# In-place state scan, four transpose slots, and a re-timed FFN epilogue in the fused SSM + ternary-FFN kernel

A Trainium2 kernel in raw Bass, reviewed for correctness before it was run.

## The reference

~~~python
import numpy as np
import jax
import jax.numpy as jnp
def _softmax(x, axis=-1):
    return jax.nn.softmax(x, axis=axis)
def _gelu(x):
    return jax.nn.gelu(x, approximate=True)
def _silu(x):
    return jax.nn.silu(x)
def _sigmoid(x):
    return jax.nn.sigmoid(x)
def _layernorm(x, axis=-1, eps=1e-05):
    m = jnp.mean(x, axis=axis, keepdims=True)
    v = jnp.var(x, axis=axis, keepdims=True)
    return (x - m) / jnp.sqrt(v + eps)
def _scatter_add(tgt, idx, src, axis=0):
    return tgt.at[idx].add(src)
def _segment_sum(src, seg, n):
    return jax.ops.segment_sum(src, seg, n)
kernel_name = 'mk_sandwich_d1_jaxref_r2_0fa37c'
def setup_inputs(seed: int=0):
    np.random.seed(seed)
    _w = jnp.asarray
    def _L0_attn_setup():
        import jax, jax.numpy as jnp
        import numpy as np
        from jax import lax
        D = 512
        K = 3
        LN_EPS = 1e-05
        def _dwconv(v, conv_w, conv_b):
            vt = jnp.transpose(v, (0, 2, 1))
            out = lax.conv_general_dilated(vt, conv_w, window_strides=(1,), padding=[(K // 2, K // 2)], dimension_numbers=('NCH', 'OIH', 'NCH'), feature_group_count=D)
            out = out + conv_b[None, :, None]
            return jnp.transpose(out, (0, 2, 1))
        key = jax.random.key(seed)
        ks = jax.random.split(key, 8)
        B, T = (8, 2048)
        x = jax.random.normal(ks[0], (B, T, D), dtype=jnp.float32)
        s = 1.0 / np.sqrt(D)
        in_proj_w = jax.random.uniform(ks[1], (D, 2 * D), jnp.float32, -s, s)
        in_proj_b = jax.random.uniform(ks[2], (2 * D,), jnp.float32, -s, s)
        conv_w = jax.random.uniform(ks[3], (D, 1, K), jnp.float32, -1.0 / np.sqrt(K), 1.0 / np.sqrt(K))
        conv_b = jax.random.uniform(ks[4], (D,), jnp.float32, -1.0 / np.sqrt(K), 1.0 / np.sqrt(K))
        logit_a = jnp.zeros((D,), jnp.float32)
        ssm_b = jnp.full((D,), 0.1, jnp.float32)
        ssm_c = jnp.ones((D,), jnp.float32)
        ssm_d = jnp.zeros((D,), jnp.float32)
        out_proj_w = jax.random.uniform(ks[5], (D, D), jnp.float32, -s, s)
        out_proj_b = jax.random.uniform(ks[6], (D,), jnp.float32, -s, s)
        ln_w = jnp.ones((D,), jnp.float32)
        ln_b = jnp.zeros((D,), jnp.float32)
        return {'x': x, 'in_proj_w': in_proj_w, 'in_proj_b': in_proj_b, 'conv_w': conv_w, 'conv_b': conv_b, 'logit_a': logit_a, 'ssm_b': ssm_b, 'ssm_c': ssm_c, 'ssm_d': ssm_d, 'out_proj_w': out_proj_w, 'out_proj_b': out_proj_b, 'ln_w': ln_w, 'ln_b': ln_b}
    _L0_attn_in = _L0_attn_setup()
    def _L0_ffn_setup():
        import jax, jax.numpy as jnp
        import numpy as np
        EMB = 512
        FF = 4 * EMB
        def _ternary(w):
            scale = jnp.maximum(jnp.mean(jnp.abs(w)), 1e-08)
            w_t = jnp.clip(jnp.round(w / scale), -1.0, 1.0)
            return w + jax.lax.stop_gradient(w_t - w)
        key = jax.random.key(seed)
        kx, k1, k2, kb1, kb2 = jax.random.split(key, 5)
        x = jax.random.normal(kx, (4, 1024, EMB), dtype=jnp.float32)
        lim1 = 1.0 / np.sqrt(EMB)
        lim2 = 1.0 / np.sqrt(FF)
        W1 = jax.random.uniform(k1, (FF, EMB), jnp.float32, -lim1, lim1)
        b1 = jax.random.uniform(kb1, (FF,), jnp.float32, -lim1, lim1)
        W2 = jax.random.uniform(k2, (EMB, FF), jnp.float32, -lim2, lim2)
        b2 = jax.random.uniform(kb2, (EMB,), jnp.float32, -lim2, lim2)
        return {'x': x, 'W1': W1, 'b1': b1, 'W2': W2, 'b2': b2}
    _L0_ffn_in = _L0_ffn_setup()
    _d = {'L0_attn_x': _L0_attn_in['x'], 'L0_attn_in_proj_w': _L0_attn_in['in_proj_w'], 'L0_attn_in_proj_b': _L0_attn_in['in_proj_b'], 'L0_attn_conv_w': _L0_attn_in['conv_w'], 'L0_attn_conv_b': _L0_attn_in['conv_b'], 'L0_attn_logit_a': _L0_attn_in['logit_a'], 'L0_attn_ssm_b': _L0_attn_in['ssm_b'], 'L0_attn_ssm_c': _L0_attn_in['ssm_c'], 'L0_attn_ssm_d': _L0_attn_in['ssm_d'], 'L0_attn_out_proj_w': _L0_attn_in['out_proj_w'], 'L0_attn_out_proj_b': _L0_attn_in['out_proj_b'], 'L0_attn_ln_w': _L0_attn_in['ln_w'], 'L0_attn_ln_b': _L0_attn_in['ln_b'], 'L0_ffn_W1': _L0_ffn_in['W1'], 'L0_ffn_b1': _L0_ffn_in['b1'], 'L0_ffn_W2': _L0_ffn_in['W2'], 'L0_ffn_b2': _L0_ffn_in['b2']}
    _x0 = _d['L0_attn_x']
    _d['L0_attn_x'] = jax.random.normal(jax.random.fold_in(jax.random.key(seed), 1), (1, 8192, 512), dtype=_x0.dtype)
    del _x0
    return _d
def reference(L0_attn_x, L0_attn_in_proj_w, L0_attn_in_proj_b, L0_attn_conv_w, L0_attn_conv_b, L0_attn_logit_a, L0_attn_ssm_b, L0_attn_ssm_c, L0_attn_ssm_d, L0_attn_out_proj_w, L0_attn_out_proj_b, L0_attn_ln_w, L0_attn_ln_b, L0_ffn_W1, L0_ffn_b1, L0_ffn_W2, L0_ffn_b2):
    def _L0_attn_ref(x, in_proj_w, in_proj_b, conv_w, conv_b, logit_a, ssm_b, ssm_c, ssm_d, out_proj_w, out_proj_b, ln_w, ln_b):
        import jax, jax.numpy as jnp
        import numpy as np
        from jax import lax
        D = 512
        K = 3
        LN_EPS = 1e-05
        def _dwconv(v, conv_w, conv_b):
            vt = jnp.transpose(v, (0, 2, 1))
            out = lax.conv_general_dilated(vt, conv_w, window_strides=(1,), padding=[(K // 2, K // 2)], dimension_numbers=('NCH', 'OIH', 'NCH'), feature_group_count=D)
            out = out + conv_b[None, :, None]
            return jnp.transpose(out, (0, 2, 1))
        B, T, _ = x.shape
        residual = x
        uv = x @ in_proj_w + in_proj_b
        u, v = (uv[..., :D], uv[..., D:])
        v = jax.nn.silu(v)
        v_local = _dwconv(v, conv_w, conv_b)
        a = jax.nn.sigmoid(logit_a).astype(v_local.dtype)
        def step(h, vt):
            h = a * h + ssm_b * vt
            return (h, ssm_c * h + ssm_d * vt)
        h0 = jnp.zeros((B, D), v_local.dtype)
        _, y_seq = lax.scan(step, h0, jnp.transpose(v_local, (1, 0, 2)))
        y_seq = jnp.transpose(y_seq, (1, 0, 2))
        out = u * jax.nn.silu(y_seq)
        out = out @ out_proj_w + out_proj_b
        h = out + residual
        mu = jnp.mean(h, axis=-1, keepdims=True)
        var = jnp.mean(jnp.square(h - mu), axis=-1, keepdims=True)
        return (h - mu) * lax.rsqrt(var + LN_EPS) * ln_w + ln_b
    def _L0_ffn_ref(x, W1, b1, W2, b2):
        import jax, jax.numpy as jnp
        import numpy as np
        EMB = 512
        FF = 4 * EMB
        def _ternary(w):
            scale = jnp.maximum(jnp.mean(jnp.abs(w)), 1e-08)
            w_t = jnp.clip(jnp.round(w / scale), -1.0, 1.0)
            return w + jax.lax.stop_gradient(w_t - w)
        h = jnp.einsum('bsd,fd->bsf', x, _ternary(W1)) + b1
        h = jax.nn.gelu(h, approximate=False)
        out = jnp.einsum('bsf,df->bsd', h, _ternary(W2)) + b2
        return out
    x = L0_attn_x
    x = x + _layernorm(_L0_attn_ref(_layernorm(x, axis=-1), L0_attn_in_proj_w, L0_attn_in_proj_b, L0_attn_conv_w, L0_attn_conv_b, L0_attn_logit_a, L0_attn_ssm_b, L0_attn_ssm_c, L0_attn_ssm_d, L0_attn_out_proj_w, L0_attn_out_proj_b, L0_attn_ln_w, L0_attn_ln_b), axis=-1)
    x = x + _layernorm(_L0_ffn_ref(_layernorm(x, axis=-1), L0_ffn_W1, L0_ffn_b1, L0_ffn_W2, L0_ffn_b2), axis=-1)
    return x
_drawn_inputs = setup_inputs
def setup_inputs(seed=0):
    import zlib
    import numpy as np
    out = dict(_drawn_inputs(seed))
    spreads = {'L0_attn_logit_a': (0.0, 0.8),
     'L0_attn_ssm_b': (0.10000000149011612, 0.6),
     'L0_attn_ssm_c': (1.0, 0.6),
     'L0_attn_ssm_d': (0.0, 0.8),
     'L0_attn_ln_w': (1.0, 0.2),
     'L0_attn_ln_b': (0.0, 0.1)}
    factors = {'L0_attn_in_proj_w': 8.0,
     'L0_attn_in_proj_b': 8.0,
     'L0_attn_conv_w': 8.0,
     'L0_attn_conv_b': 8.0,
     'L0_attn_out_proj_w': 8.0,
     'L0_attn_out_proj_b': 35.704,
     'L0_ffn_b1': 64.0,
     'L0_ffn_b2': 64.0}
    for name, (base, spread) in spreads.items():
        noise = np.random.default_rng([zlib.crc32(name.encode()), seed]).standard_normal(out[name].shape)
        drawn = base * np.exp(spread * noise) if base else spread * noise
        out[name] = jnp.asarray(drawn.astype(out[name].dtype))
    for name, factor in factors.items():
        out[name] = (out[name] * factor).astype(out[name].dtype)
    return out
~~~

## The kernel before

This version passed the check below.

Parts that the change does not touch are left out, as marked.

~~~python
from contextlib import ExitStack
import concourse.bass as bass
from concourse import mybir
P = 128
D = 512
TT = 512
NB = TT // P
KC = D // P
LAG = 3
X_SLOTS = 4
G_SLOTS = 3
H_SLOTS = 4
T_SLOTS = 2
EPS = 1e-5
ACT_SCALE = 2048.0
F32 = mybir.dt.float32
F32R = mybir.dt.float32r
F16 = mybir.dt.float16
U32 = mybir.dt.uint32
ALU = mybir.AluOpType
ACT = mybir.ActivationFunctionType
AX = mybir.AxisListType
BIN, CW, CB, LA, SB, SC, SD, B1 = 0, 8, 20, 24, 28, 32, 36, 40
NPAR = 56
A_SLOTS = 2 * NB
W_SLOTS = NB
AT_F_ADD, AT_F_STATS, AT_F_AGGR = 0.0, 0.8, 1.6
AT_F_NORM = (2.7, 3.3, 4.4, 5.0)
AT_PAIR = (2.2, 5.0)
AT_LN1 = 9.0
AT_NORMS, AT_NORMS_END = 7.7, 6.7
AT_T3_HI = (15.2, 15.6, 17.1, 17.3)
AT_T3_LO = (15.3, 15.7, 17.15, 17.35)
AT_T3_HI_END, AT_T3_LO_END = (14.15, 14.4, 15.3, 16.2), (14.17, 14.19, 15.4, 16.25)
AT_V = (8.9, 8.95, 16.3, 17.2)
AT_V_2 = (16.2, 16.3, 17.2, 17.3)
AT_FRONT_2, AT_T_LO_2 = (10.5, 11.5, 12.5, 13.5), (10.6, 11.6, 12.6, 13.6)
W_PAIRS, W_OUT, W_NORMS = 8, 12, 15
W_GPSIMD = (0, 1, 2, 3, 4, 5, 7, 13, *range(W_NORMS, 28, 2))
AT_W_PAIRS = (5.7, 6.5, 7.46, 7.48, 7.6, 7.7, 7.8, 7.9)
AT_SCALE_LAST = (10.3, 10.6, 11.3, 11.6)
AT_FRONT = (7.5, 7.6, 7.7, 7.8)
AT_T_LO = (7.55, 7.65, 7.75, 7.85)
ABS_AFTER_V = {(0, 0): range(0, 3), (0, 2): range(3, 6),
               (1, -1): range(6, 12), (1, 0): range(12, 14), (1, 1): range(14, 16)}
def at_w(i):
    if i < W_PAIRS:
        return AT_PAIR[0] + 1.5 + .45 * i
    if i < W_NORMS:
        return AT_NORMS + (-.1, 3.9, 6.9)[i - W_OUT]
    return .62 * (i - W_NORMS)
def run(items):
    for _, work in sorted(items, key=lambda item: item[0]):
        work()
def spread(at, step, works):
    return [(at + step * i, w) for i, w in enumerate(works)]
def build(nc, x, w_in, w_out, w1t, w2t, params, rows, out):
    T = x.shape[0]
    NT = T // TT
    FF = w1t.shape[1]
    FC = FF // P
    def half(n):
        return (9 if n is not None else 7) * FC // 16
    STEPS = range(-1, NT + 2)
    x_d = x.rearrange("(t j p) d -> t p j d", p=P, j=NB)
    out_d = out.rearrange("(t j p) d -> t j p d", p=P, j=NB)
    w_in_d = w_in.rearrange("(k p) n -> p k n", p=P)
    w_out_d = w_out.rearrange("(k p) n -> p k n", p=P)
    w1_d = w1t.rearrange("(k p) (q n) -> q k p n", p=P, n=512)
    w2_d = w2t.rearrange("(c p) n -> c p n", p=P)
    NQ = FF // 512
    BQ = 512 // P
    chunks = [w1_d[i // KC, i % KC] for i in range(KC * NQ)] + [w2_d[c] for c in range(FC)]
    NCH = len(chunks)
    with ExitStack() as ctx:
        def sb(name, shape, dt=F32):
            return ctx.enter_context(nc.sbuf_tensor(name, shape, dt))
        def sem(name):
            return ctx.enter_context(nc.semaphore(name))
        win_hi = sb("win_hi", [P, KC, 2 * D], F16)
        win_lo = sb("win_lo", [P, KC, 2 * D], F16)
        wo_hi = sb("wo_hi", [P, KC, D], F32R)
        wo_lo = sb("wo_lo", [P, KC, D], F32R)
        w1 = sb("w1", [P, KC, FF], F16)
        w2 = sb("w2", [P, FC, D], F16)
        row = sb("row", [P, 4, D])
        ob_row, lnw_row, lnb_row, b2_row = (row[:, i, :] for i in range(4))
        ident = sb("ident", [P, P])
        par = sb("par", [P, NPAR])
        xs = sb("xs", [P, X_SLOTS, NB, D])
        xn = sb("xn", [P, D])
        tp = sb("tp", [P, T_SLOTS, 2, D], F16)
        hb = sb("hb", [P, NB, D])
        x1T = sb("x1T", [P, 2, 2 * KC, TT], F16)
        x3T = sb("x3T", [P, 2 * KC, TT], F16)
        vb = sb("vb", [P, 2 * KC * (TT + 2)])
        v = vb[:, :].rearrange("p (s k t) -> p s k t", s=2, k=KC)
        wf = vb[:, 0:KC * 2 * D].rearrange("p (k n) -> p k n", k=KC)
        vl = sb("vl", [P, 2, TT])
        ss = sb("ss", [P, 2, TT])
        yb = sb("yb", [P, KC, TT])
        g_hi = sb("g_hi", [P, KC, TT], F32R)
        g_lo = sb("g_lo", [P, KC, TT], F32R)
        gg = sb("gg", [P, G_SLOTS, TT])
        wch = xs[:, X_SLOTS - 2:, :, :].rearrange("p s j d -> p (s j) d")
        h_hi = sb("h_hi", [P, H_SLOTS, TT], F16)
        h_lo = sb("h_lo", [P, H_SLOTS, TT], F16)
        bn = sb("bn", [P, 5, NB, 6])
        mv = sb("mv", [P, 5, NB, 2])
        ve = sb("ve", [P, 5, NB])
        rs1 = sb("rs1", [P, 4, NB])
        nm1 = sb("nm1", [P, 4, NB])
        rsc = sb("rsc", [P, 3, NB])
        c0 = sb("c0", [P, 4, NB])
        rs4 = sb("rs4", [P, NB])
        nm4 = sb("nm4", [P, NB])
        mhalf = sb("mhalf", [P, NB])
        carry = sb("carry", [P, KC])
        tmp4 = sb("tmp4", [P, 3, NB])
        ones = sb("ones", [P, P])
        wmax = sb("wmax", [P, 8])
        wrow = sb("wrow", [P, 4])
        sig = sb("sig", [P, 1])
        inv_sig = sb("inv_sig", [P, 1])
        bu_sig = sb("bu_sig", [P, KC])
        a_par = sb("a_par", [P, KC])
        cb_par = sb("cb_par", [P, KC])
        f_sc = sb("f_sc", [P, FC])
        f_inv = sb("f_inv", [P, FC])
        asum = sb("asum", [P, NCH])
        thr = sb("thr", [P, 4])
        thr_s = sb("thr_s", [P, 2])
        misc = [ctx.enter_context(nc.psum_tensor(f"misc{i}", [P, 512], F32)) for i in range(2)]
        f1b = [ctx.enter_context(nc.psum_tensor(f"f1b{i}", [P, 512], F32)) for i in range(2)]
        f2b = [ctx.enter_context(nc.psum_tensor(f"f2b{i}", [P, 512], F32)) for i in range(NB)]
# ... lines 136 to 151 left out
        xn_ok, x1_hi, x1_lo, v_mm, v_ok = sem("xn_ok"), sem("x1_hi"), sem("x1_lo"), sem("v_mm"), sem("v_ok")
        transposed = [sem(f"transposed{i}") for i in range(T_SLOTS)]
        left_ok, right_ok = sem("left_ok"), sem("right_ok")
        tap1, tap0, tap2, scan_ok, carry_ok, dv_ok, y_ok, sy_ok, u_mm, g_ok, ghi_ok, glo_ok = (
            sem("tap1"), sem("tap0"), sem("tap2"), sem("scan_ok"), sem("carry_ok"), sem("dv_ok"),
            sem("y_ok"), sem("sy_ok"), sem("u_mm"), sem("g_ok"), sem("ghi_ok"), sem("glo_ok"))
        res_ok, resb_ok, o_mm, h_ok, a1_ok, a2_ok, x1_ok, n3_ok, x3_hi, x3_lo = (
            sem("res_ok"), sem("resb_ok"), sem("o_mm"), sem("h_ok"), sem("a1_ok"), sem("a2_ok"),
# ... lines 160 to 167 left out
        for s in STEPS:
# ... lines 169 to 174 left out
            groups += us + os_ + vs
        misc_no = {g: i for i, g in enumerate(groups)}
        reader = {"u": g_ok, "v": v_ok, "o": h_ok}
        blocks = []
        for s in STEPS:
            _, c, n, _ = tiles(s)
            blocks += [("t1", n, j) for j in range(NB)] if n is not None else []
            blocks += [("t3", c, j) for j in range(NB)] if c is not None else []
        block_no = {b: i for i, b in enumerate(blocks)}
        def wait_transposed(eng, m):
            eng.wait_ge(transposed[m % T_SLOTS], 16 * (m // T_SLOTS + 1))
        def wait_tile(eng, kind, t):
            for j in range(NB - T_SLOTS, NB):
                wait_transposed(eng, block_no[kind, t, j])
        def bank(kind, t, i):
# ... lines 190 to 213 left out
        def _(sp):
# ... lines 215 to 241 left out
            def transpose(kind, t, j):
                if kind == "t1":
                    dst, split = x1T[:, t % 2], x1_lo
                    if t > 1 and j == 0:
                        sp.wait_ge(u_mm, KC * (t - 1))
                else:
                    dst, split = x3T_of(t), x3_lo
                    if t == NT - 2 and j == 0:
                        sp.wait_ge(u_mm, KC * (t + 1))
                    elif t > 0 and j == 0:
                        sp.wait_ge(f1_mm, FC * min(t, NT - 2))
                r = block_no[kind, t, j] % T_SLOTS
                sp.wait_ge(split, NB * t + j + 1)
                sp.dma_start_transpose(dst[:, :, j * P:(j + 1) * P],
                                       tp[:, r].rearrange("p h d -> p (h d)")).then_inc(transposed[r], 16)
            def transposes(kind, t):
# ... lines 258 to 270 left out
            sp.dma_start(yb[:, :, :], w_out_d).then_inc(wout_in, 16)
            for j, part in enumerate((range(8, 12), range(12, 14), range(14, 16), range(16, NCH))):
                transpose("t1", 1, j)
                for i in part:
# ... lines 275 to 279 left out
            for i in range(W_SLOTS, 2 * W_SLOTS):
                load_to_convert(i)
            for j, i in enumerate(range(2 * W_SLOTS, 2 * W_SLOTS + NB)):
                transpose("t1", 2, j)
                load_to_convert(i)
# ... lines 285 to 420 left out
        def _(ve_):
            chain = [0]
            def link(ins):
                ins.then_inc(prep, 1)
                chain[0] += 1
                ve_.wait_ge(prep, chain[0])
            def stats(ln, t, j, src):
                if t > 0:
                    ve_.wait_ge(mv_ok[ln], NB * (t - 1) + j + 1)
                ve_.bn_stats(raw_stats(ln)[:, j, :], src).then_inc(bn_ok[ln], 1)
            def aggr(ln, t, j):
                ve_.wait_ge(bn_ok[ln], NB * t + j + 1)
                if t > 0:
                    ve_.wait_ge(rs_ok[ln], t)
                ve_.bn_aggr(mean_var(ln)[:, j, :], raw_stats(ln)[:, j, :]).then_inc(mv_ok[ln], 1)
            def lo(t, j):
                i = FC * t + j
                ve_.wait_ge(hh_ok, i + 1)
                ve_.scalar_tensor_tensor(out=h_lo[:, i % H_SLOTS, :], in0=gg[:, i % G_SLOTS, :],
                                         scalar=f_sc[:, j:j + 1], in1=h_hi[:, i % H_SLOTS, :],
                                         op0=ALU.mult, op1=ALU.subtract).then_inc(hl_ok, 1)
            def f_add(e, j):
                if e == NT - 1:
                    ve_.wait_ge(f2_sum, j + 1)
                elif j == 0:
                    ve_.wait_ge(f2_mm, FC * (e + 1))
                if e + 1 < NT:
                    ve_.wait_ge(x3_lo, NB * (e + 1) + j + 1)
                else:
                    ve_.wait_ge(out_st[j], 16 * e)
                ve_.tensor_tensor(hb[:, j, :], f2b[j][:, :], b2_row, ALU.add).then_inc(f_ok, 1)
            def f_stats(e, j):
                ve_.wait_ge(f_ok, NB * e + j + 1)
                stats(4, e, j, hb[:, j, :])
            def epilogue(e):
                return (spread(AT_F_ADD, .2, [lambda j=j: f_add(e, j) for j in range(NB)])
                        + spread(AT_F_STATS, .2, [lambda j=j: f_stats(e, j) for j in range(NB)])
                        + spread(AT_F_AGGR, .05, [lambda j=j: aggr(4, e, j) for j in range(NB)]))
            def ln1(n, at=AT_LN1):
                def st(j):
                    if n == 0:
                        ve_.wait_ge(x0_in[j], 16)
                    elif j == 0:
                        ve_.wait_ge(x_in[n % X_SLOTS], 16 * (n // X_SLOTS + (1 if n % X_SLOTS else 0)))
                    stats(0, n, j, xs[:, n % X_SLOTS, j, :])
                return (spread(at, .01, [lambda j=j: st(j) for j in range(NB)])
                        + spread(at + .04, .001, [lambda j=j: aggr(0, n, j) for j in range(NB)]))
            def conv_scan(c):
                def taps(b, first):
                    i = KC * c + b
                    if first:
                        ve_.wait_ge(tap1, i + 1)
                        if b == 0:
                            ve_.wait_ge(left_ok, c + 1)
                            ve_.wait_ge(right_ok, c + 1)
                        src, w, done = v[:, c % 2, b, 0:TT], par[:, CW + b:CW + b + 1], tap0
                    else:
                        ve_.wait_ge(tap0, i + 1)
                        src, w, done = v[:, c % 2, b, 2:TT + 2], par[:, CW + 8 + b:CW + 9 + b], tap2
                    dst = vl[:, i % 2, :]
                    ve_.scalar_tensor_tensor(out=dst, in0=src, scalar=w, in1=dst,
                                             op0=ALU.mult, op1=ALU.add).then_inc(done, 1)
                def scan(b):
                    i = KC * c + b
                    ve_.wait_ge(tap2, i + 1)
                    if i >= 2:
                        ve_.wait_ge(y_ok, i - 1)
                        ve_.wait_ge(carry_ok, i - 1)
                    if c > 0:
                        ve_.wait_ge(carry_ok, i - KC + 1)
                    ve_.tensor_tensor_scan(out=ss[:, i % 2, :], data0=a_par[:, b:b + 1].to_broadcast([P, TT]),
                                           data1=vl[:, i % 2, :],
                                           initial=carry[:, b:b + 1] if c > 0 else 0.0,
                                           op0=ALU.mult, op1=ALU.add).then_inc(scan_ok, 1)
                def y(b):
                    i = KC * c + b
                    ve_.wait_ge(scan_ok, i + 1)
                    ve_.wait_ge(dv_ok, i + 1)
                    dst = yb[:, b, :]
                    ve_.scalar_tensor_tensor(out=dst, in0=ss[:, i % 2, :], scalar=cb_par[:, b:b + 1], in1=dst,
                                             op0=ALU.mult, op1=ALU.add).then_inc(y_ok, 1)
                items = []
                for b, at in zip(range(0, KC, 2), AT_PAIR):
                    items += spread(at, .2, [lambda b=b: taps(b, True), lambda b=b: taps(b + 1, True),
                                             lambda b=b: taps(b, False), lambda b=b: taps(b + 1, False)])
                    items += spread(at + .9, .4, [lambda b=b: scan(b), lambda b=b: scan(b + 1)])
                    items += spread(at + 1.8, .2, [lambda b=b: y(b), lambda b=b: y(b + 1)])
                return items
            def gate(c, b):
                i = KC * c + b
                ve_.wait_ge(sy_ok, i + 1)
                ve_.wait_ge(u_mm, i + 1)
                dst = yb[:, b, :]
                ve_.scalar_tensor_tensor(out=dst, in0=bank("u", c, b)[:, :], scalar=bu_sig[:, b:b + 1], in1=dst,
                                         op0=ALU.add, op1=ALU.mult).then_inc(g_ok, 1)
            def gate_lo(c, b):
                ve_.wait_ge(ghi_ok, KC * c + b + 1)
                ve_.tensor_tensor(g_lo[:, b, :], yb[:, b, :], g_hi[:, b, :].bitcast(F32),
                                  ALU.subtract).then_inc(glo_ok, 1)
            def t_lo(kind, t, j):
                src, ok, done = (xn[:, :], x1_hi, x1_lo) if kind == "t1" else (hb[:, j, :], x3_hi, x3_lo)
                r = block_no[kind, t, j] % T_SLOTS
                ve_.wait_ge(ok, NB * t + j + 1)
                ve_.scalar_tensor_tensor(out=tp[:, r, 1, :], in0=src, scalar=ACT_SCALE, in1=tp[:, r, 0, :],
                                         op0=ALU.mult, op1=ALU.subtract).then_inc(done, 1)
            def h_add(c, j):
                ve_.wait_ge(o_mm, NB * c + j + 1)
                ve_.wait_ge(resb_ok, NB * c + j + 1)
                ve_.scalar_tensor_tensor(out=hb[:, j, :], in0=bank("o", c, j)[:, :], scalar=inv_sig[:, 0:1],
                                         in1=hb[:, j, :], op0=ALU.mult, op1=ALU.add).then_inc(h_ok, 1)
            def h_stats(c, j):
                ve_.wait_ge(h_ok, NB * c + j + 1)
                stats(1, c, j, hb[:, j, :])
            def norms(c):
# ... lines 535 to 555 left out
                def n3(j):
                    if j == 0:
                        ve_.wait_ge(rs_ok[3], c + 1)
                    ve_.tensor_scalar(hb[:, j, :], xsl[:, j, :], mean_var(3)[:, j, 0:1], rsc[:, 2, j:j + 1],
                                      ALU.subtract, ALU.mult).then_inc(n3_ok, 1)
                kinds = [a1, a2, b_stats, lambda j: aggr(2, c, j), x1, c_stats, lambda j: aggr(3, c, j), n3]
                return spread(AT_NORMS if c < NT - 2 else AT_NORMS_END, .25, [lambda f=f, j=j: f(j) for f in kinds for j in range(NB)])
            def setup_in_proj():
                for k in range(KC):
# ... lines 565 to 590 left out
            def setup_params():
                ve_.wait_ge(par_in, 16)
                link(ve_.tensor_scalar(bu_sig[:, :], par[:, BIN:BIN + KC], sig[:, 0:1], None, ALU.mult))
                link(ve_.tensor_tensor(cb_par[:, :], par[:, SC:SC + KC], par[:, SB:SB + KC], ALU.mult))
                ve_.wait_ge(tanh_ok, 1)
                ve_.tensor_scalar(a_par[:, :], a_par[:, :], 1.0, 0.5, ALU.add, ALU.mult).then_inc(a_ok, 1)
                ve_.wait_ge(a_ok, 1)
                link(ve_.tensor_scalar(f_inv[:, :].bitcast(U32), par[:, B1:B1 + FC].bitcast(U32), 0x7FFFFFFF, None,
# ... lines 599 to 632 left out
            for s in STEPS:
# ... lines 634 to 641 left out
                if s == 1:
                    for b, at in zip(range(0, KC, 2), AT_PAIR):
                        items += spread(at + 2.1, .1, [lambda b=b: gate(c, b), lambda b=b: gate(c, b + 1),
                                                       lambda b=b: gate_lo(c, b), lambda b=b: gate_lo(c, b + 1)])
                    items += ln1(n, AT_PAIR[0] + .85)
                    items += [(at, lambda j=j: t_lo("t1", n, j)) for j, at in enumerate(AT_T_LO)]
                    items += [(AT_W_PAIRS[i], lambda i=i: ternary(i)) for i in range(W_PAIRS)]
                if fa is not None:
                    items += spread(1.2, 1, [lambda j=j: lo(fa, j) for j in range(half(n))])
                if s == 2:
                    items += [(at_w(i) + 1.2, lambda i=i: ternary(i)) for i in range(W_NORMS, NCH - NB)]
# ... lines 653 to 672 left out
                if s == -1:
                    setup_split(range(KC))
                    run(ln1(1))
                    setup_split(range(KC, 2 * KC))
                    for j, part in enumerate(((), (1, 3), (5, 7), (9, 11))):
                        for i in part:
                            abs_sum(i)
# ... lines 680 to 690 left out
                if c is not None:
                    for j in range(NB):
# ... lines 693 to 695 left out
                        if j:
                            h_stats(c, j - 1)
                            if j > 1:
                                aggr(1, c, j - 2)
                    h_stats(c, NB - 1)
                    aggr(1, c, NB - 2)
                    aggr(1, c, NB - 1)
                    items = norms(c)
                if s == 2:
                    items += ln1(n, 9.9)
                    items += [(at, lambda j=j: t_lo("t1", n, j)) for j, at in enumerate(AT_T_LO_2)]
                if s == 1:
                    items += [(at_w(i), lambda i=i: ternary(i)) for i in range(W_OUT, W_NORMS)]
                if fa is not None:
                    items += spread(half(n) + (.2 if s == 2 or n is None else 1.2), 1,
                                    [lambda j=j: lo(fa, j) for j in range(half(n), FC)])
                if c is not None:
                    items += [(at, lambda j=j: t_lo("t3", c, j)) for j, at in enumerate(AT_T3_LO if n is not None else AT_T3_LO_END)]
                run(items)
            e = NT - 1
            for j in range(NB + 1):
                if j < NB:
                    f_add(e, j)
                    f_stats(e, j)
                    aggr(4, e, j)
                if j:
                    ve_.wait_ge(fn_ok, NB * e + j)
                    ve_.tensor_tensor(hb[:, j - 1, :], hb[:, j - 1, :], xs[:, e % X_SLOTS, j - 1, :],
                                      ALU.add).then_inc(fin_last, 1)
        @block.scalar
        def _(act):
            def gelu(t, j):
                i = FC * t + j
                act.wait_ge(f1_mm, i + 1)
                if i >= G_SLOTS:
                    act.wait_ge(hl_ok, i - G_SLOTS + 1)
                act.activation(gg[:, i % G_SLOTS, :], f1b[i % 2][:, :], ACT.Gelu,
                               bias=par[:, B1 + j:B1 + j + 1], scale=1.0 / ACT_SCALE).then_inc(gelu_ok, 1)
            def hi(t, j):
                i = FC * t + j
                act.wait_ge(gelu_ok, i + 1)
                if i >= H_SLOTS:
                    act.wait_ge(f2_mm, i - H_SLOTS + 1)
                else:
                    act.wait_ge(abs_ok[0], NCH // 2)
                act.activation(h_hi[:, i % H_SLOTS, :], gg[:, i % G_SLOTS, :], ACT.Copy,
                               scale=f_sc[:, j:j + 1]).then_inc(hh_ok, 1)
            def ffn(t, js):
                return (spread(js[0], 1, [lambda j=j: gelu(t, j) for j in js])
                        + spread(js[0] + 1.1, 1, [lambda j=j: hi(t, j) for j in js]))
            def ffn_norm(e, j):
                if j == 0:
                    act.wait_ge(rs_ok[4], e + 1)
                act.activation(hb[:, j, :], hb[:, j, :], ACT.Identity, bias=nm4[:, j:j + 1],
                               scale=rs4[:, j:j + 1]).then_inc(fn_ok, 1)
            def centre_tap(c, b):
                i = KC * c + b
                act.wait_ge(v_ok, i + 1)
                if i >= 2:
                    act.wait_ge(scan_ok, i - 1)
                    act.wait_ge(dv_ok, i - 1)
                act.activation(vl[:, i % 2, :], v[:, c % 2, b, 1:TT + 1], ACT.Identity,
                               bias=par[:, CB + b:CB + b + 1], scale=par[:, CW + 4 + b:CW + 5 + b]).then_inc(tap1, 1)
            def d_conv(c, b):
                i = KC * c + b
                act.wait_ge(tap2, i + 1)
                if c > 0:
                    act.wait_ge(glo_ok, i - KC + 1)
                elif b == 0:
                    act.wait_ge(wo_l, KC)
                act.activation(yb[:, b, :], vl[:, i % 2, :], ACT.Copy,
                               scale=par[:, SD + b:SD + b + 1]).then_inc(dv_ok, 1)
            def residual(c, j):
                if c > 0:
                    act.wait_ge(x3_lo, NB * (c - 1) + j + 1)
                if c > 1:
                    act.wait_ge(out_st[j], 16 * (c - 1))
                act.activation(hb[:, j, :], xs[:, c % X_SLOTS, j, :], ACT.Identity, bias=nm1[:, c % 4, j:j + 1],
                               scale=rs1[:, c % 4, j:j + 1]).then_inc(res_ok, 1)
            def silu_y(c, b):
                act.wait_ge(y_ok, KC * c + b + 1)
                act.activation(yb[:, b, :], yb[:, b, :], ACT.Silu).then_inc(sy_ok, 1)
            def gate_hi(c, b):
                act.wait_ge(g_ok, KC * c + b + 1)
                if b == 0 and c > 0:
                    act.wait_ge(o_mm, NB * c)
                act.activation(g_hi[:, b, :], yb[:, b, :], ACT.Copy).then_inc(ghi_ok, 1)
            def norm_x(n, j):
                i = NB * n + j
                if j == 0:
                    act.wait_ge(rs_ok[0], n + 1)
                if i > 0:
                    act.wait_ge(x1_lo, i)
                act.activation(xn[:, :], xs[:, n % X_SLOTS, j, :], ACT.Identity, bias=nm1[:, n % 4, j:j + 1],
                               scale=rs1[:, n % 4, j:j + 1]).then_inc(xn_ok, 1)
            def t_hi(kind, t, j):
                src, ok, done = (xn[:, :], xn_ok, x1_hi) if kind == "t1" else (hb[:, j, :], n3_ok, x3_hi)
                m = block_no[kind, t, j]
                act.wait_ge(ok, NB * t + j + 1)
                if m >= T_SLOTS:
                    wait_transposed(act, m - T_SLOTS)
                act.activation(tp[:, m % T_SLOTS, 0, :], src, ACT.Copy, scale=ACT_SCALE).then_inc(done, 1)
            def front(n, j):
                norm_x(n, j)
                t_hi("t1", n, j)
            def silu_v(n, b):
# ... lines 802 to 806 left out
                if n > 0 and b == 0:
                    act.wait_ge(left_ok, n)
                    if n > 1:
                        act.wait_ge(right_ok, n - 1)
                act.activation(v[:, n % 2, b, 1:TT + 1], bank("v", n, b)[:, :], ACT.Silu,
                               bias=par[:, BIN + KC + b:BIN + KC + b + 1], scale=inv_sig[:, 0:1]).then_inc(v_ok, 1)
            def abs_sum(i):
# ... lines 814 to 823 left out
            act.wait_ge(par_in, 16)
            act.activation(a_par[:, :], par[:, LA:LA + KC], ACT.Tanh, scale=0.5).then_inc(tanh_ok, 1)
            for s in STEPS:
                fa, c, n, e = tiles(s)
                items = []
                if e is not None:
                    items += [(at, lambda j=j: ffn_norm(e, j)) for j, at in enumerate(AT_F_NORM)]
                if c is not None:
                    for b, at in zip(range(0, KC, 2), AT_PAIR):
                        items += spread(at - .3, .15, [lambda b=b: centre_tap(c, b), lambda b=b: centre_tap(c, b + 1)])
                        items += spread(at + 1.2, .4, [lambda b=b: d_conv(c, b), lambda b=b: d_conv(c, b + 1)])
                if fa is not None:
                    items += ffn(fa, range(half(n)))
                if s == 1:
                    for b, at in zip(range(0, KC, 2), AT_PAIR):
                        items += spread(at + 2.05, .1, [lambda b=b: silu_y(c, b), lambda b=b: silu_y(c, b + 1),
                                                        lambda b=b: gate_hi(c, b), lambda b=b: gate_hi(c, b + 1)])
                    items += spread(AT_PAIR[0] + .9, .01, [lambda j=j: residual(c, j) for j in range(NB)])
                    items += [(at, lambda j=j: front(n, j)) for j, at in enumerate(AT_FRONT)]
                    items += [(AT_PAIR[1] + at, lambda b=b: silu_v(n, b)) for b, at in enumerate((3.0, 3.01, 3.02, 3.03))]
                    run(items)
                    items = [lambda j=j: t_hi("t3", c, j) for j in range(NB)]
# ... lines 846 to 879 left out
                if s == 2:
                    items += [(at, lambda j=j: front(n, j)) for j, at in enumerate(AT_FRONT_2)]
                    items += [(at, lambda j=j: scale_w2(j)) for j, at in enumerate(AT_SCALE_LAST, FC - NB)]
                if n is not None:
                    for b, at in enumerate(AT_V if s != 2 else AT_V_2):
                        if s == -1:
                            items.append((at, lambda j=b: front(1, j)))
                        items.append((at, lambda b=b: silu_v(n, b)))
                        items += [(at, lambda i=i: abs_sum(2 * i)) for i in ABS_AFTER_V.get((n, b), ())]
                if c is not None:
                    items += [(at, lambda j=j: t_hi("t3", c, j))
                              for j, at in enumerate(AT_T3_HI if n is not None else AT_T3_HI_END)]
                run(items)
            for j in range(NB):
# ... lines 894 to 896 left out
        def _(pool):
            chain = [0]
            def link(ins):
                ins.then_inc(pool_ok, 1)
                chain[0] += 1
                pool.wait_ge(pool_ok, chain[0])
            def rstd(ln, t, dst, last, js=slice(0, NB)):
                pool.wait_ge(mv_ok[ln], NB * t + js.stop)
                link(pool.tensor_scalar(ve[:, ln, js], mean_var(ln)[:, js, 1], EPS, None, ALU.add))
                ins = pool.tensor_tensor(dst, ve[:, ln, js], mhalf[:, js], ALU.pow)
                if last:
                    ins.then_inc(rs_ok[ln], 1)
                else:
                    link(ins)
            def rstd_x(n):
                if n > 3:
                    pool.wait_ge(res_ok, NB * (n - 3))
                rstd(0, n, rs1[:, n % 4, :], False)
                link(pool.tensor_tensor(tmp4[:, 0, :], mean_var(0)[:, :, 0], rs1[:, n % 4, :], ALU.mult))
                pool.tensor_scalar(nm1[:, n % 4, :], tmp4[:, 0, :], -1.0, None, ALU.mult).then_inc(rs_ok[0], 1)
            def rstd_b(c):
                rstd(2, c, rsc[:, 1, :], False)
                pool.tensor_tensor(c0[:, c % 4, :], mean_var(2)[:, :, 0], rsc[:, 1, :], ALU.mult).then_inc(rs_ok[2], 1)
            def rstd_f(e, js=slice(0, NB)):
                if e > 0:
                    pool.wait_ge(fn_ok, NB * e)
                rstd(4, e, rs4[:, js], False, js)
                link(pool.tensor_tensor(tmp4[:, 1, js], mean_var(4)[:, js, 0], rs4[:, js], ALU.mult))
                link(pool.tensor_tensor(tmp4[:, 2, js], tmp4[:, 1, js], c0[:, e % 4, js], ALU.add))
                pool.tensor_scalar(nm4[:, js], tmp4[:, 2, js], -1.0, None, ALU.mult).then_inc(rs_ok[4], 1)
            def finish(e, j):
                pool.wait_ge(fn_ok, NB * e + j + 1)
                pool.tensor_tensor(hb[:, j, :], hb[:, j, :], xs[:, e % X_SLOTS, j, :], ALU.add).then_inc(fin_ok, 1)
            def keep_state(c, b):
                i = KC * c + b
                pool.wait_ge(scan_ok, i + 1)
                pool.tensor_copy(carry[:, b:b + 1], ss[:, i % 2, TT - 1:TT]).then_inc(carry_ok, 1)
            def add_bias(c, j):
                pool.wait_ge(res_ok, NB * c + j + 1)
                pool.tensor_tensor(hb[:, j, :], hb[:, j, :], ob_row, ALU.add).then_inc(resb_ok, 1)
            def edges(n):
                if n < NT:
                    pool.wait_ge(v_ok, KC * (n + 1))
                if n == 0:
                    pool.memset(v[:, 0, :, 0:1], 0.0).then_inc(left_ok, 1)
                    return
                if n < NT:
                    if n > 1:
                        pool.wait_ge(tap2, KC * (n - 1))
                    pool.tensor_copy(v[:, n % 2, :, 0:1], v[:, (n - 1) % 2, :, TT:TT + 1]).then_inc(left_ok, 1)
                    pool.tensor_copy(v[:, (n - 1) % 2, :, TT + 1:TT + 2], v[:, n % 2, :, 1:2]).then_inc(right_ok, 1)
                else:
                    pool.memset(v[:, (n - 1) % 2, :, TT + 1:TT + 2], 0.0).then_inc(right_ok, 1)
            pool.memset(ident[:, :], 0.0).then_inc(const_ok, 1)
            pool.memset(ones[:, :], 1.0).then_inc(const_ok, 1)
            pool.wait_ge(const_ok, 2)
            pool.affine_select(out=ident[:, :], in_=ident[:, :], compare_op=ALU.not_equal, fill=1.0, base=0,
                               pattern=[[-1, P]], channel_multiplier=1).then_inc(const_ok, 1)
            link(pool.memset(mhalf[:, :], -0.5))
            for s in STEPS:
                fa, c, n, e = tiles(s)
                if e is not None:
                    rstd_f(e)
                    for j in range(NB):
                        finish(e, j)
                items = []
                if c is not None:
                    for b, at in zip(range(0, KC, 2), AT_PAIR):
                        items += spread(at + 1.0, .4, [lambda b=b: keep_state(c, b), lambda b=b: keep_state(c, b + 1)])
                if s == 1:
                    items.append((AT_PAIR[0] + 1.0, lambda: rstd_x(n)))
                    items.append((at_w(0) - .01, lambda: pool.wait_ge(thr_ok, 2)))
                    items += [(at_w(i), lambda i=i: first_summand(pool, i, tp_ok)) for i in range(W_PAIRS) if i in W_GPSIMD]
                if s == 2:
                    items += [(at_w(i), lambda i=i: first_summand(pool, i, tp_ok)) for i in range(W_NORMS, NCH) if i in W_GPSIMD]
                run(items)
                if n is not None and s > 2:
                    rstd_x(n)
                if s < 0:
                    rstd_x(0)
                    rstd_x(1)
                if c == 0:
                    pool.wait_ge(row_in, 16)
                    for j in range(NB):
                        add_bias(c, j)
                    rstd(1, c, rsc[:, 0, :], True)
                    first_summand(pool, 13, tp_ok)
                    rstd_b(c)
                    edges(n)
                    rstd(3, c, rsc[:, 2, :], True)
                    continue
                if c is not None:
                    for j in range(NB):
                        add_bias(c, j)
                if c is not None:
                    rstd(1, c, rsc[:, 0, :], True)
                    if s == 2:
                        rstd_x(n)
                    rstd_b(c)
                    rstd(3, c, rsc[:, 2, :], True)
# ... lines 997 to 1002 left out
def kernel(**inputs):
# ... lines 1004 to 1024 left out
    args = [nc.dram_tensor(n, a.shape, mybir.dt.from_np(a.dtype), kind="ExternalInput").ap() for n, a in arrays.items()]
    out = nc.dram_tensor("out_dram", arrays["x_dram"].shape, F32, kind="ExternalOutput").ap()
# ... lines 1027 to 1030 left out
~~~

## The change

The change drops the separate scan output buffer `ss` and lets the recurrence overwrite the convolution result in `vl`, moving the slot's ordering onto the D-term read, the y read and the carry copy. The freed SBUF pays for two more staging slots in `tp`, so all four blocks of a tile can be split without waiting for one another's transposes. The FFN epilogue's statistics move ahead of the first low-half split on VectorE. GpSimd's final residual adds are interleaved with the carry copies instead of all coming first.

~~~diff
--- before.py
+++ after.py
@@ -9,9 +9,9 @@
 LAG = 3
 X_SLOTS = 4
 G_SLOTS = 3
 H_SLOTS = 4
-T_SLOTS = 2
+T_SLOTS = 4
 EPS = 1e-5
 ACT_SCALE = 2048.0
 F32 = mybir.dt.float32
 F32R = mybir.dt.float32r
@@ -23,10 +23,11 @@
 BIN, CW, CB, LA, SB, SC, SD, B1 = 0, 8, 20, 24, 28, 32, 36, 40
 NPAR = 56
 A_SLOTS = 2 * NB
 W_SLOTS = NB
-AT_F_ADD, AT_F_STATS, AT_F_AGGR = 0.0, 0.8, 1.6
+AT_F_ADD, AT_F_STATS, AT_F_AGGR = 0.0, 0.8, 1.15
 AT_F_NORM = (2.7, 3.3, 4.4, 5.0)
+AT_FINISH = (3.1, 3.5, 5.0, 5.1)
 AT_PAIR = (2.2, 5.0)
 AT_LN1 = 9.0
 AT_NORMS, AT_NORMS_END = 7.7, 6.7
 AT_T3_HI = (15.2, 15.6, 17.1, 17.3)
@@ -96,9 +97,8 @@
         vb = sb("vb", [P, 2 * KC * (TT + 2)])
         v = vb[:, :].rearrange("p (s k t) -> p s k t", s=2, k=KC)
         wf = vb[:, 0:KC * 2 * D].rearrange("p (k n) -> p k n", k=KC)
         vl = sb("vl", [P, 2, TT])
-        ss = sb("ss", [P, 2, TT])
         yb = sb("yb", [P, KC, TT])
         g_hi = sb("g_hi", [P, KC, TT], F32R)
         g_lo = sb("g_lo", [P, KC, TT], F32R)
         gg = sb("gg", [P, G_SLOTS, TT])
@@ -453,10 +453,10 @@
                 ve_.wait_ge(f_ok, NB * e + j + 1)
                 stats(4, e, j, hb[:, j, :])
             def epilogue(e):
                 return (spread(AT_F_ADD, .2, [lambda j=j: f_add(e, j) for j in range(NB)])
-                        + spread(AT_F_STATS, .2, [lambda j=j: f_stats(e, j) for j in range(NB)])
-                        + spread(AT_F_AGGR, .05, [lambda j=j: aggr(4, e, j) for j in range(NB)]))
+                        + spread(AT_F_STATS, .1, [lambda j=j: f_stats(e, j) for j in range(NB)])
+                        + spread(AT_F_AGGR, .01, [lambda j=j: aggr(4, e, j) for j in range(NB)]))
             def ln1(n, at=AT_LN1):
                 def st(j):
                     if n == 0:
                         ve_.wait_ge(x0_in[j], 16)
@@ -482,23 +482,21 @@
                                              op0=ALU.mult, op1=ALU.add).then_inc(done, 1)
                 def scan(b):
                     i = KC * c + b
                     ve_.wait_ge(tap2, i + 1)
-                    if i >= 2:
-                        ve_.wait_ge(y_ok, i - 1)
-                        ve_.wait_ge(carry_ok, i - 1)
+                    ve_.wait_ge(dv_ok, i + 1)
                     if c > 0:
                         ve_.wait_ge(carry_ok, i - KC + 1)
-                    ve_.tensor_tensor_scan(out=ss[:, i % 2, :], data0=a_par[:, b:b + 1].to_broadcast([P, TT]),
+                    ve_.tensor_tensor_scan(out=vl[:, i % 2, :], data0=a_par[:, b:b + 1].to_broadcast([P, TT]),
                                            data1=vl[:, i % 2, :],
                                            initial=carry[:, b:b + 1] if c > 0 else 0.0,
                                            op0=ALU.mult, op1=ALU.add).then_inc(scan_ok, 1)
                 def y(b):
                     i = KC * c + b
                     ve_.wait_ge(scan_ok, i + 1)
                     ve_.wait_ge(dv_ok, i + 1)
                     dst = yb[:, b, :]
-                    ve_.scalar_tensor_tensor(out=dst, in0=ss[:, i % 2, :], scalar=cb_par[:, b:b + 1], in1=dst,
+                    ve_.scalar_tensor_tensor(out=dst, in0=vl[:, i % 2, :], scalar=cb_par[:, b:b + 1], in1=dst,
                                              op0=ALU.mult, op1=ALU.add).then_inc(y_ok, 1)
                 items = []
                 for b, at in zip(range(0, KC, 2), AT_PAIR):
                     items += spread(at, .2, [lambda b=b: taps(b, True), lambda b=b: taps(b + 1, True),
@@ -751,10 +749,10 @@
             def centre_tap(c, b):
                 i = KC * c + b
                 act.wait_ge(v_ok, i + 1)
                 if i >= 2:
-                    act.wait_ge(scan_ok, i - 1)
-                    act.wait_ge(dv_ok, i - 1)
+                    act.wait_ge(y_ok, i - 1)
+                    act.wait_ge(carry_ok, i - 1)
                 act.activation(vl[:, i % 2, :], v[:, c % 2, b, 1:TT + 1], ACT.Identity,
                                bias=par[:, CB + b:CB + b + 1], scale=par[:, CW + 4 + b:CW + 5 + b]).then_inc(tap1, 1)
             def d_conv(c, b):
                 i = KC * c + b
@@ -929,9 +927,9 @@
                 pool.tensor_tensor(hb[:, j, :], hb[:, j, :], xs[:, e % X_SLOTS, j, :], ALU.add).then_inc(fin_ok, 1)
             def keep_state(c, b):
                 i = KC * c + b
                 pool.wait_ge(scan_ok, i + 1)
-                pool.tensor_copy(carry[:, b:b + 1], ss[:, i % 2, TT - 1:TT]).then_inc(carry_ok, 1)
+                pool.tensor_copy(carry[:, b:b + 1], vl[:, i % 2, TT - 1:TT]).then_inc(carry_ok, 1)
             def add_bias(c, j):
                 pool.wait_ge(res_ok, NB * c + j + 1)
                 pool.tensor_tensor(hb[:, j, :], hb[:, j, :], ob_row, ALU.add).then_inc(resb_ok, 1)
             def edges(n):
@@ -954,13 +952,12 @@
                                pattern=[[-1, P]], channel_multiplier=1).then_inc(const_ok, 1)
             link(pool.memset(mhalf[:, :], -0.5))
             for s in STEPS:
                 fa, c, n, e = tiles(s)
+                items = []
                 if e is not None:
                     rstd_f(e)
-                    for j in range(NB):
-                        finish(e, j)
-                items = []
+                    items += [(at, lambda j=j: finish(e, j)) for j, at in enumerate(AT_FINISH)]
                 if c is not None:
                     for b, at in zip(range(0, KC, 2), AT_PAIR):
                         items += spread(at + 1.0, .4, [lambda b=b: keep_state(c, b), lambda b=b: keep_state(c, b + 1)])
                 if s == 1:
~~~

## The check

The check is the build for the chip, then a run in the instruction-level simulator with its race detector on. The run must end, and the outputs must be finite and agree with the reference within bounds. The ways it can end:

A. it passes
B. a data race: two accesses to the same memory (SBUF, PSUM or DRAM) that nothing orders, a PSUM bank conflict among them
C. a semaphore race: a wait that different increments can meet, or an increment or clear that is not ordered with a wait and can change what the wait sees
D. deadlock or hang: instructions wait on each other for ever, whether the build finds the cycle, the simulator stops, or the run times out
E. NaN or inf turns up in an output or on the way
F. wrong values: finite, but they differ from the reference by more than the check allows
G. a read of memory that was never written or still holds another tile's data, or an access out of bounds
H. the build refuses the kernel: no space, an operand or instruction that the hardware rules do not allow, or a check of the builder such as low-precision accumulation
I. the chip stops the program with an error

## The review, before the run

**`vl` in place (most risk).** Slot `i % 2` is written by `centre_tap` (ACT) and updated by the two `taps` (VE). `d_conv` (ACT) then reads it, `scan` (VE) overwrites it, and `y` (VE) and `keep_state` (GpSimd) read it.
- `d_conv` needs the unscanned values. `scan` now has `ve_.wait_ge(dv_ok, i + 1)`. Safe.
- `y` and `keep_state` both wait for `scan_ok` at `i + 1`. Safe.
- Reuse by tap `i` needs y and carry of `i - 2`. `act.wait_ge(y_ok, i - 1)` and `act.wait_ge(carry_ok, i - 1)` are exactly those counts. The dropped `scan_ok` and `dv_ok` waits follow from `y_ok`.
- The waits dropped from `scan` guarded only `ss`. The carry input keeps `carry_ok >= i - KC + 1`.
- Output and `data1` are the same access pattern. The own-engine read-after-write is covered by `tap2`, which the Trainium skill's VectorE page requires.

**Deadlock from the new edges.** Inferred tiles are n=s+1, c=s-1, fa=s-2, e=s-3.
- VE `scan(0)` at 3.1 waits for ACT `d_conv(0)` at 3.4. ACT first runs gelu 3 (3.0; needs `lo(0)`, VE 1.2), hi 2 (3.1), and norms at 2.7 and 3.3 (need the last `aggr`, VE 1.18). None needs VE work after 3.1, provided PE issues f1(3) before f2(2).
- `scan(1)` at 3.5 waits for 3.8, and `lo(2)` at 3.2 is already past. `scan(2)` at 5.9 waits for 6.2, behind gelu 6 (needs `lo(3)`, 4.2) and hi 5. `scan(3)` at 6.3 waits for 6.6. No cycle.
- `centre_tap` 2 and 3 (4.7, 4.85) wait for y at 4.0 and 4.2, and carries at 3.2 and 3.6. All are earlier.
- At s=1 carries 0 and 1 precede the `thr_ok` wait (3.69). `rstd_x` needs `ln1` at 3.05–3.09, before `scan(0)`. The residuals (3.10–3.13) have no wait at c=0.

**GpSimd order.** It is finish 0 (3.1), carry 0 (3.2), finish 1 (3.5), carry 1 (3.6), finish 2 and 3 (5.0, 5.1), then carry 2 and 3 (6.0, 6.4). Finish 2 and 3 need norms at ACT 4.4 and 5.0. The last sits behind `centre_tap` 3, which needs only carry 1. Finishes still precede `add_bias`, and `residual` still waits for `out_st`.

**Transpose slots.**
- `t_hi` waits for block `m - 4`, a weaker wait than `m - 2`, so it adds no cycle.
- `t_lo` inherits the slot guard through `x1_hi` or `x3_hi`.
- `wait_tile` becomes `range(0, 4)` and checks every block directly, so nothing relies on the old chain.
- Each slot has its own semaphore. Block m+4's increment follows m's full 16 through `t_hi`, `t_lo` and SP, so no wait is ambiguous.
- The WAR waits on `x1T` and `x3T` stay on SP at j = 0, in order.
- All transposes issue from SP, one stream, so the wait that the skill's DMA page requires between two transposing streams is not needed.

**Space.** `tp` grows from 4096 to 8192 bytes per partition and `ss` returns 4096. The net is zero, which matters because the visible tensors already total about 207 KiB. Slots are 2048 bytes, so alignment holds. Two extra semaphores should fit.

**Epilogue.** Adds run 0–0.6, stats 0.8–1.1 and aggr 1.15–1.18, all before `lo(0)` at 1.2. Each keeps its `f_ok`, `bn_ok`, `mv_ok` and `rs_ok` waits.

**Numerics.** The arithmetic is the same, with no new uninitialised read. `initial` is still 0.0 at c=0.

**Least trust.** `scan` waits on an ACT item placed 0.3 later in the order. An unseen ACT item just before `d_conv` that needs VE work just after `scan` would close a cycle. The likeliest place is weight scaling at s=2, where `ternary(19)` sits at 3.68 between `scan(1)` and `d_conv(1)`. The other is `wo_l` at c=0, if it is produced late. The visible code gives no sign of either.

A 0.86, B 0.03, C 0.01, D 0.06, E 0.005, F 0.015, G 0.005, H 0.01, I 0.005

Forecast: A

## The result

The version passed the check.

## An earlier try

An earlier version of this change deadlocked:

~~~text
DeadlockException: Deadlock detected!
simulate(): machine quiescent with 51 timeline(s) still parked — deadlock:
  core 0 I-13282: parked on SemWait { wait: SyncWait { sync_type: semaphore, id: 177, ant_name: Some("carry_ok"), wait_mode: sem_ge_imm, wait_value: Some(9), wait_reg: None }, receive_overhead_ns: 8 }
  core 0 I-13285: parked on DeviceAcquire { device: Engine { engine: Activation, component: WAIT_STAGE }, role: OTHER, parts: DeviceParts { mask: 65535, mode: 0 } }
  core 0 I-1535: parked on DeviceAcquire { device: Engine { engine: PE, component: WAIT_STAGE }, role: OTHER, parts: DeviceParts { mask: 65535, mode: 0 } }
  core 0 I-1535: parked on SemWait { wait: SyncWait { sync_type: semaphore, id: 198, ant_name: Some("gelu_ok"), wait_mode: sem_ge_imm, wait_value: Some(22), wait_reg: None }, receive_overhead_ns: 29 }
  core 0 I-1536: parked on DeviceAcquire { device: Engine { engine: PE, component: WAIT_STAGE }, role: OTHER, parts: DeviceParts { mask: 65535, mode: 0 } }
  core 0 I-1537: parked on DeviceAcquire { device: Engine { engine: PE, component: WAIT_STAGE }, role: OTHER, parts: DeviceParts { mask: 65535, mode: 0 } }
[cut]
~~~

From that version to this one:

~~~diff
--- before.py
+++ after.py
@@ -20,18 +20,19 @@
 ALU = mybir.AluOpType
 ACT = mybir.ActivationFunctionType
 AX = mybir.AxisListType
 BIN, CW, CB, LA, SB, SC, SD, B1 = 0, 8, 20, 24, 28, 32, 36, 40
 NPAR = 56
 A_SLOTS = 2 * NB
 W_SLOTS = NB
 AT_F_ADD, AT_F_STATS, AT_F_AGGR = 0.0, 0.8, 1.15
 AT_F_NORM = (2.7, 3.3, 4.4, 5.0)
+AT_FINISH = (3.1, 3.5, 5.0, 5.1)
 AT_PAIR = (2.2, 5.0)
 AT_LN1 = 9.0
 AT_NORMS, AT_NORMS_END = 7.7, 6.7
 AT_T3_HI = (15.2, 15.6, 17.1, 17.3)
 AT_T3_LO = (15.3, 15.7, 17.15, 17.35)
 AT_T3_HI_END, AT_T3_LO_END = (14.15, 14.4, 15.3, 16.2), (14.17, 14.19, 15.4, 16.25)
 AT_V = (8.9, 8.95, 16.3, 17.2)
 AT_V_2 = (16.2, 16.3, 17.2, 17.3)
 AT_FRONT_2, AT_T_LO_2 = (10.5, 11.5, 12.5, 13.5), (10.6, 11.6, 12.6, 13.6)
@@ -946,23 +947,22 @@
                     pool.memset(v[:, (n - 1) % 2, :, TT + 1:TT + 2], 0.0).then_inc(right_ok, 1)
             pool.memset(ident[:, :], 0.0).then_inc(const_ok, 1)
             pool.memset(ones[:, :], 1.0).then_inc(const_ok, 1)
             pool.wait_ge(const_ok, 2)
             pool.affine_select(out=ident[:, :], in_=ident[:, :], compare_op=ALU.not_equal, fill=1.0, base=0,
                                pattern=[[-1, P]], channel_multiplier=1).then_inc(const_ok, 1)
             link(pool.memset(mhalf[:, :], -0.5))
             for s in STEPS:
                 fa, c, n, e = tiles(s)
+                items = []
                 if e is not None:
                     rstd_f(e)
-                    for j in range(NB):
-                        finish(e, j)
-                items = []
+                    items += [(at, lambda j=j: finish(e, j)) for j, at in enumerate(AT_FINISH)]
                 if c is not None:
                     for b, at in zip(range(0, KC, 2), AT_PAIR):
                         items += spread(at + 1.0, .4, [lambda b=b: keep_state(c, b), lambda b=b: keep_state(c, b + 1)])
                 if s == 1:
                     items.append((AT_PAIR[0] + 1.0, lambda: rstd_x(n)))
                     items.append((at_w(0) - .01, lambda: pool.wait_ge(thr_ok, 2)))
                     items += [(at_w(i), lambda i=i: first_summand(pool, i, tp_ok)) for i in range(W_PAIRS) if i in W_GPSIMD]
                 if s == 2:
                     items += [(at_w(i), lambda i=i: first_summand(pool, i, tp_ok)) for i in range(W_NORMS, NCH) if i in W_GPSIMD]
~~~

## Which parts matter

Each of these was run through the same check:

- the change without its part at lines 755 to 756 (from `act.wait_ge(scan_ok, i - 1)`) of the kernel before: failed with a data race ("RaceCondition: Single-core race (core 0) / WRITE(vl) without proper synchronization with prior op READ(vl) which is Pool instruction #21, but this WRITE is only synchronized with Pool instructions through #20. / Prior Instruction I-16140 :  PL TensorCopy wait:S[scan_ok]>=1 out=[dt.float32@carry_set:[[4, 128], [1, 1]]] in=[dt.float32@vl_set+511:[[1024, 128], [1, 1]]]  update:S[carry_ok]++1")

## Why

The pass settles that this version runs to the end in the simulator, free of races and within bounds. Two other runs show which lines carry it.

**Reuse of a `vl` slot.** `centre_tap` for block `i` overwrites slot `i % 2`, which `y` (VectorE) and `keep_state` (GpSimd) of block `i - 2` now read. Its new waits order both reads:

- `act.wait_ge(y_ok, i - 1)`
- `act.wait_ge(carry_ok, i - 1)`

With the old pair kept (`scan_ok`, `dv_ok`), the run failed with a race: a write of `vl` against a Pool `TensorCopy` that waits for `S[scan_ok]>=1`. That is `keep_state` for i = 0. `scan_ok` says that the scan has written the slot, not that its readers are done. The message does not name the writing instruction. The first unordered writer in the printed code is `centre_tap` on i = 2. The run does not test the `y_ok` half by itself.

**Order of the finishes on GpSimd.** The earlier try had the same `centre_tap` waits, but all four `finish` calls stood before the carry copies. It parked on `carry_ok` at 9. On ScalarE, `i - 1 = 9` gives i = 10, which is c = 2, b = 2. A VectorE `scan` waiting for 9 would be c = 3, a later step, which the FFN at `gelu_ok` 22 (tile 1, j = 5, position 5.0) had not let it reach.

Tile numbers per step are inferred, since `tiles` is not printed. With c = 2 goes e = 0, the first step that has finishes. In code order:

- ScalarE: `ffn_norm(0, 2)` at 4.4, `centre_tap(2, 2)` at 4.7, `centre_tap(2, 3)` at 4.85, `ffn_norm(0, 3)` at 5.0.
- GpSimd, earlier try: `finish(0, 0)` to `finish(0, 3)`, then `keep_state(2, 0)`.

`centre_tap(2, 2)` waits for carry 9, which `keep_state(2, 0)` makes. That copy stands behind `finish(0, 3)`, which waits for `fn_ok` at 4. `ffn_norm(0, 3)` makes that, and it stands behind `centre_tap(2, 2)`. The cycle is closed.

In the kernel before, the same GpSimd order was harmless. The carry wait for slot reuse then stood in `scan` on VectorE, and `centre_tap` waited for `v_ok`, `scan_ok` and `dv_ok`, not for a carry. Moving the wait to ScalarE put it in front of the norm that GpSimd needed.

`AT_FINISH = (3.1, 3.5, 5.0, 5.1)` opens the cycle. Carries 0 and 1 stand at 3.2 and 3.6, behind no finish but 0 and 1, whose norms stand at 2.7 and 3.3. Finish 3 comes after both carries that the two centre taps need. By the same count, finish 3 placed before carry 1 would block `centre_tap` 3 at 4.85 (not run).

**Scan in place.** `ve_.wait_ge(dv_ok, i + 1)` keeps the scan from overwriting values that `d_conv` still reads. Without it nothing orders that ScalarE read against the scan's write (not run). The wait points to a later position (3.1 for 3.4). It can be met because, in the printed code, the VectorE work that the ScalarE items before `d_conv` need stands earlier than the scan.

**Transpose slots.** `range(NB - T_SLOTS, NB)` becomes all four blocks, one semaphore for each slot. `tp` gains the 4096 bytes per partition that `ss` gave up.

The evidence does not settle whether the extra slots or the earlier statistics matter: neither was run apart. No times are given, so nothing shows a gain.

## On a chip

The VectorE page of the Trainium skill warns about outputs that partly overlap the input of a single-source op in a two-port mode; it does not cover a `tensor_tensor_scan` whose `out` and `data1` are exactly the same addresses. The pass shows that form right in the simulator only, and nothing shown measures it on a chip.

## The review in hindsight

The forecast was right. The step that decided it was "Finish 2 and 3 need norms at ACT 4.4 and 5.0. The last sits behind `centre_tap` 3, which needs only carry 1", together with carries 0 and 1 standing ahead of both finishes on GpSimd. That is the loop that the earlier try had closed into a cycle, there already at `centre_tap` 2 and carry 0. The other decisive step, that the reuse waits in `centre_tap` are "exactly those counts", is borne out in its carry half by the run that kept the old waits; the `y_ok` half was not run apart.

One weakness, seen afterwards, is the ranking. The least trust went to `scan` waiting for `d_conv`, while the tight place shown by a run is the loop from `centre_tap` through the carry copy and the finishes to `ffn_norm`. The review checked that loop in one bullet on `centre_tap` 2 and 3 and one short paragraph on GpSimd. It did not say that `AT_FINISH` is what makes the new `carry_ok` wait legal, nor that finish 3 placed before carry 1 would block `centre_tap` 3.

## What to carry to other kernels

When a buffer is removed and another is reused in its place, check that the next writer waits for the readers of the old value on every engine, and not for its writer alone; the race detector caught that slip in the run that kept the old waits. When a wait moves from one engine to another, list what the new engine has queued behind it and check whether the producer stands behind work that needs any of it. Include the first step in which all the work kinds are present, since the cycle here needed finishes and centre taps in the same step.
